# A change to a kernel

A Trainium2 kernel in raw Bass for eight cores. Each change is traced through the code before it is run; then its result is given, and at the end why.

## The inputs

From the reference program:

~~~python
kernel_name = 'mk_conv_seq_d4_conv_nchw384_r4_48164e'
~~~

The reference program's inputs, by name, type and shape, before any split over the cores:

~~~text
x: float32 [16, 96, 16, 16]
L0_conv_norm1_w: float32 [96]
L0_conv_norm2_w: float32 [96]
L0_conv_w_qkv: float32 [96, 288]
L0_conv_b_qkv: float32 [288]
L0_conv_w_proj: float32 [96, 96]
L0_conv_b_proj: float32 [96]
L0_conv_w_mlp1: float32 [96, 384]
L0_conv_b_mlp1: float32 [384]
L0_conv_w_mlp2: float32 [384, 96]
L0_conv_b_mlp2: float32 [96]
L1_conv_weight: float32 [96, 1, 3, 3]
L1_conv_bias: float32 [96]
L2_conv_W1: float32 [8, 96]
L2_conv_W2_1: float32 [8, 12]
L2_conv_W2_2: float32 [8]
L2_conv_W3: float32 [8, 96]
L2_conv_Wfc: float32 [96, 24]
L3_conv_g1: float32 [96]
L3_conv_b1: float32 [96]
L3_conv_Wc: float32 [96, 16, 3, 3]
L3_conv_g2: float32 [96]
L3_conv_b2: float32 [96]
L3_conv_w_fc1: float32 [96, 384]
L3_conv_b_fc1: float32 [384]
L3_conv_w_fc2: float32 [384, 96]
L3_conv_b_fc2: float32 [96]
~~~

## The kernel

This version passes the check below. Parts that the changes do not touch are left out, as marked.

~~~python
from contextlib import ExitStack
import numpy as np
import concourse.bass as bass
from concourse import mybir
F32 = mybir.dt.float32
F32R = mybir.dt.float32r
I32 = mybir.dt.int32
ALU = mybir.AluOpType
ACT = mybir.ActivationFunctionType
AX = mybir.AxisListType
CORES = 8
BATCH, DIM, SIDE = 16, 96, 16
IMGS = BATCH // CORES
PIX = SIDE * SIDE
HEADS, WIN, SHIFT = 8, 8, 4
HD = DIM // HEADS
WTOK = WIN * WIN
WSIDE = SIDE // WIN
NWIN = WSIDE * WSIDE
HPAIRS = HEADS // 2
DVE_KEYS, ACT_KEYS = (3, 1), (2, 3)
HROWS = 32
OUTR = HPAIRS * HROWS
HID = 4 * DIM
MT = HID // 128
GROUPS = 6
GC = DIM // GROUPS
ITERS = 25
EPS = 1e-6
LN_EPS = 1e-5
TINY = 2.0 ** -60
INV_EPS = float(np.float32(1.0) / np.float32(EPS))
RANK = 8
GROWS = 32
PAIRS = GROUPS // 2
PCH = 2 * GC
SLOTS = 4
HALF = SLOTS * GC
BLK = SIDE // 2
OUTER = BLK + 1
PADW = SIDE + 2
BCOL = BLK * BLK
OCOL = OUTER * OUTER
PIXELS = [(r, c) for r in range(2) for c in range(2)]
NEAR = [(dy, dx) for dy in range(2) for dx in range(2)]
FACTOR_GROUPS = ((0, 1), (2, 3), (4, 5))
RATIO_GROUPS = ((0, 2), (1, 3), (4, 5))
FACTOR_PLACE = {g: (c, h) for c, pair in enumerate(FACTOR_GROUPS) for h, g in enumerate(pair)}
RATIO_PLACE = {g: (c, h) for c, pair in enumerate(RATIO_GROUPS) for h, g in enumerate(pair)}
FOUR, TWO = slice(0, 2), slice(2, 3)
PARTS = (FOUR, TWO)
PART_GROUPS = ((0, 1, 2, 3), (4, 5))
SCALE = float(HD) ** -0.5
UNROLL = ((0, SHIFT, SIDE - SHIFT), (SIDE - SHIFT, 0, SHIFT))
FIX = 2.0 ** -16
BOUND = 2.0 ** 15
WMIN = 2.0 ** -14
SQRT2 = float(np.float32(np.sqrt(2.0)))
LN_EXP_SET, SIGMOID_SET, GELU_SET = 6, 2, 10
V_N1, V_N2, V_BQ, V_BK, V_BV, V_BPROJ, V_BM2, V_L1B, V_G2, V_B2, V_BF2, V_W21 = range(12)
V_L1W = 12
V_W1 = V_L1W + 9
V_W3 = V_W1 + GROWS
V_BM1 = V_W3 + GROWS
# ... lines 65 to 67 left out
V_HM = V_B1 + 1
V_PM = V_HM + GROWS
V_GS = V_PM + PAIRS
V_N = V_GS + 1
C_ID = 0
C_SLOT = C_ID + 128
C_RECROW = C_SLOT + 2 * PCH
C_RECCOL = C_RECROW + 128
C_COLMASK = C_RECCOL + 128
C_PLACE = C_COLMASK + PAIRS * GC
C_PLACEONE = C_PLACE + GC + GROUPS * PCH
C_BACK = C_PLACEONE + 3 * GC
C_HEADS = C_BACK + SLOTS * PCH
C_CENTRE = C_HEADS + HROWS
C_N = C_CENTRE + DIM
# ... lines 83 to 110 left out
def program(nc, t):
    ctx = ExitStack()
    with ctx:
        def sb(name, shape, dt=F32):
            return ctx.enter_context(nc.sbuf_tensor(name, shape, dt))
        image = [ctx.enter_context(nc.psum_tensor(f"image{j}", [128, PAIRS, 512], F32)) for j in range(IMGS)]
        bank = [image[i // PAIRS][:, i % PAIRS] for i in range(IMGS * PAIRS)]
        bank += [ctx.enter_context(nc.psum_tensor(f"sums{j}", [128, 512], F32))[:, :] for j in range(IMGS)]
        vec = sb("vec", [128, V_N])
        con = sb("con", [128, C_N])
        wrow = sb("wrow", [DIM, GC * 9])
        wqkv = sb("wqkv", [DIM, 3 * DIM])
# ... lines 123 to 134 left out
        def place(g, c):
            at = C_PLACE + GC + g * PCH - c * GC
            return con[0:DIM, at:at + PCH]
        def place_sum(c):
            at = C_PLACEONE + GC - c * GC
            return con[0:DIM, at:at + PCH]
        def back(s):
            return con[:, C_BACK + s * PCH:C_BACK + s * PCH + PCH]
        def v(col, n=1, rows=DIM):
            return vec[0:rows, col:col + n]
        xw = sb("xw", [DIM, IMGS, PIX])
        x = sb("x", [DIM, IMGS, PIX])
        xn = sb("xn", [DIM, IMGS, PIX])
        sq = sb("sq", [DIM, IMGS, PIX])
        qs = sb("qs", [DIM, IMGS, PIX])
        ks = sb("ks", [DIM, IMGS, PIX])
        kb = sb("kb", [DIM, IMGS, HEADS, PIX])
        vb = sb("vb", [128, IMGS, NWIN, OUTR])
        sx = sb("sx", [128, IMGS * 2, HEADS, WTOK])
        mx = sb("mx", [128, IMGS * 2, HEADS])
        rsum = sb("rsum", [OUTR, IMGS, PIX])
        pbias = sb("pbias", [DIM, 1])
        bk_heads = sb("bk_heads", [DIM, HEADS])
        pt = sb("pt", [128, IMGS * 2, HPAIRS, 128])
        ao = sb("ao", [OUTR, IMGS, PIX])
        hid = sb("hid", [128, IMGS, MT, PIX])
# ... lines 161 to 202 left out
        names = """ld_xw ld_x ld_vec ld_wqkv ld_wrow ld_con ld_w96 ld_w128 ld_wfc out_done mean_made vb_zero xq_zero tap w_tot
            ld_band
            a_sq a_var a_ln a_rs a_xn w_fold w_inv w_sums w_rec w_abs w_norm m1_fold
            b_qk b_kn b_qn b_v b_q b_kh b_kb b_ka b_kp b_va b_s b_mx b_sub b_exp b_pt b_pta b_ptd b_sums b_ln b_rs b_o b_ao b_pb b_pbs b_pr b_h
            c_sq c_var c_ln c_rs c_xn d_f1 d_g d_f2 d_x1 d_clip d_int d_gt d_qn d_hi d_lo diag_made
            f_c f_y f_pool g_mm g_cmb g_log g_lgs f_s
            h_c h_zc h_sq h_sq_act h_var h_ln h_rs h_g h_xm h_sum h_put h_s1 h_s1r h_nx h_init rec0 r0
# ... lines 210 to 212 left out
        S = {n: ctx.enter_context(nc.semaphore(n)) for n in names}
        block = ctx.enter_context(nc.Block())
        def tokens(w):
            return slice(w * WTOK, w * WTOK + WTOK)
        def full(a):
            return a[tuple(slice(None) for _ in a.shape)]
        def made_values(j, e):
            return bank[VAL[j]][64 * e:64 * e + 64, 0:NWIN * DIM // 2].rearrange("p (w g s) -> p w g s", w=NWIN, g=HPAIRS)
        def own_values(j, e):
            return vb[64 * e:64 * e + 64, j].rearrange("p w (g s) -> p w g s", g=HPAIRS)[:, :, :, e * HD:e * HD + HD]
        def pixels(tile, j):
            return tile[:, j].rearrange("p r c -> p (r c)")
        def half_parts(h):
            return slice(h * HALF, h * HALF + HALF)
        def parity(tile, j, row, col):
            return tile[:, j].rearrange("p (i r k c) -> p i r k c", r=2, k=BLK, c=2)[:, :, row, :, col]
        def outer(cols, dy, dx):
            return cols.rearrange("p (i k) -> p i k", i=OUTER)[:, dy:dy + BLK, dx:dx + BLK]
        def square(cols):
            return cols.rearrange("p (i k) -> p i k", i=BLK)
        def recon_of(j, chunks):
            return image[j][:, chunks, 0:OCOL]
        def corr_of(j, chunks):
            return image[j][:, chunks, 0:BCOL]
        QK, VAL, SCORE, PROB, OUT, SUMS, PROJ, WTOT = (0, 1), (2, 3), (4, 5, 6, 7), (0, 1, 2, 3), (4, 6), (5, 7), (0, 1), 6
        VAR_A, VAR_C = (6, 7), (0, 2)
        F1, F2 = ((1, 3, 4), (6, 7, 0)), (5, 6)
        TAPS, GATE, BIAS = (5, 4), 7, 5
        LN1, PUT, PUT_SUM = (3, 4), (5, 6), (7, 3)
        SUM = (6, 7)
        BACK, LN2 = (0, 3), (1, 4)
        K1, K2, FILL = ((2, 0, 6), (5, 3, 7)), (1, 4), 2
        sums = [bank[SUM[j]][:, 0:BCOL] for j in range(IMGS)]
        def sums_over(j, chunks):
            return sums[j].unsqueeze(1).to_broadcast([128, chunks.stop - chunks.start, BCOL])
        def load_functions(act, which):
            act.add_instruction(mybir.InstLoadActFuncSet(act_func_set_id=which, name=nc.get_next_instruction_name(),
                                                         engine=mybir.EngineType.Activation))
        @block.sync
        def _(sp):
            def load(dst, src):
                sp.dma_start(full(dst), full(t[src])).then_inc(S["ld_" + src], 16)
            load(xw, "xw")
            load(vec, "vec")
            sp.wait_ge(S["ld_xw"], 16)
            sp.wait_ge(S["ld_wqkv"], 16)
            sp.wait_ge(S["ld_vec"], 16)
            load(wrow, "wrow")
            load(con, "con")
            load(band, "band")
            load(w128, "w128")
            load(x, "x")
            load(w96, "w96")
            load(wfc, "wfc")
            for j in range(IMGS):
                sp.wait_ge(S["k_out"], j + 1)
                sp.dma_start(t["out"][:, j], out_t[:, j]).then_inc(S["out_done"], 16)
            sp.wait_ge(S["out_done"], 32)
        @block.gpsimd
        def _(pool):
            nc.gpsimd.memset(vb[:, :, :, :], 0.0).then_inc(S["vb_zero"], 1)
            for tile in (xq_high, xq_low):
                nc.gpsimd.memset(tile[:, :, :, :].bitcast(F32), 0.0).then_inc(S["xq_zero"], 1)
            nc.gpsimd.memset(hf[:, :, :, :], 1.0 / DIM).then_inc(S["h_init"], 1)
            pool.wait_ge(S["ld_vec"], 16)
            for j in range(IMGS):
                pool.wait_ge(S["b_kn"], j + 1)
                for h in range(DVE_KEYS[j] + ACT_KEYS[j], HEADS):
                    nc.gpsimd.tensor_scalar(kb[:, j, h, :], ks[:, j, :], v(V_BK), v(V_HM + h), ALU.add, ALU.mult).then_inc(S["b_kp"], 1)
            pool.wait_ge(S["ld_con"], 16)
            pool.wait_ge(S["w_inv"], 1)
            nc.gpsimd.tensor_scalar(wcol[:, :], col_mask, wsum[:, 1:2], 0.0, ALU.mult, ALU.add).then_inc(S["w_sums"], 1)
            nc.gpsimd.tensor_scalar(wpair[:, :], v(V_PM, PAIRS), wsum[:, 1:2], 0.0, ALU.mult, ALU.add).then_inc(S["w_sums"], 1)
            pool.wait_ge(S["w_rec"], 1)
            for c in range(PAIRS):
                pool.wait_ge(S["w_abs"], 2 * c + 2)
                w_in = band[:, 1, c].rearrange("p n o -> p (n o)")
                at = PAIRS * GC + c
                nc.gpsimd.tensor_scalar(w_in, w_in, wrec[:, at:at + 1], 0.0, ALU.mult, ALU.add).then_inc(S["w_norm"], 1)
                w_out = band[:, 0, c].rearrange("p n (s o) -> p (n s) o", o=GC)
                nc.gpsimd.tensor_tensor(w_out, w_out, wrec[:, c * GC:c * GC + GC].unsqueeze(1)
                                        .to_broadcast([128, len(NEAR) * SLOTS, GC]), ALU.mult).then_inc(S["w_norm"], 1)
            pool.wait_ge(S["h_g"], 2)
            nc.gpsimd.tensor_scalar(zx[:, 1], zx[:, 1], v(V_B1), EPS, ALU.add, ALU.max).then_inc(S["h_xm"], 1)
        @block.scalar
        def _(act):
            act.dma_start(full(wqkv), full(t["wqkv"])).then_inc(S["ld_wqkv"], 16)
            load_functions(act, LN_EXP_SET)
            def log_exp(y_out, src, bias, scale, logs, done, n):
                nc.scalar.activation(y_out, src, ACT.Ln, bias=bias).then_inc(S[logs], 1)
                act.wait_ge(S[logs], n)
                nc.scalar.activation(y_out, y_out, ACT.Exp, scale=scale).then_inc(S[done], 1)
            act.wait_ge(S["ld_vec"], 16)
            for j in range(IMGS):
                act.wait_ge(S["a_var"], j + 1)
                log_exp(sq[:, j, :], bank[VAR_A[j]][0:DIM, 0:PIX], EPS, -0.5, "a_ln", "a_rs", j + 1)
            def queries(j):
                act.wait_ge(S["b_qn"], j + 1)
                nc.scalar.activation(qs[:, j, :], qs[:, j, :], ACT.Identity, bias=v(V_BQ)).then_inc(S["b_q"], 1)
            def keys(j):
                act.wait_ge(S["b_kn"], j + 1)
                for h in range(DVE_KEYS[j], DVE_KEYS[j] + ACT_KEYS[j]):
                    nc.scalar.activation(kb[:, j, h, :], ks[:, j, :], ACT.Identity, scale=v(V_HM + h), bias=bk_heads[:, h:h + 1]
                                         ).then_inc(S["b_ka"], 1)
            act.wait_ge(S["b_kh"], 1)
            for j in range(IMGS):
                queries(j)
                keys(j)
            def exps(k):
                act.wait_ge(S["b_sub"], k + 1)
                nc.scalar.activation(sx[:, k], sx[:, k], ACT.Exp, scale=SCALE).then_inc(S["b_exp"], 1)
            def transposed(k):
                act.wait_ge(S["b_pt"], k + 1)
                nc.scalar.copy(pt[:, k].rearrange("p h n -> p (h n)"), bank[PROB[k]][:, :]).then_inc(S["b_pta"], 1)
            def values(j):
                act.wait_ge(S["b_v"], j + 1)
                for e in range(2):
                    nc.scalar.copy(own_values(j, e), made_values(j, e)).then_inc(S["b_va"], 1)
            def reciprocal_sums(j):
                act.wait_ge(S["b_sums"], j + 1)
                log_exp(rsum[:, j, :], bank[SUMS[j]][0:OUTR, 0:PIX], 0.0, -1.0, "b_ln", "b_rs", j + 1)
            exps(0)
            act.wait_ge(S["vb_zero"], 1)
            values(0)
            values(1)
            exps(1)
            transposed(0)
            exps(2)
            exps(3)
            act.wait_ge(S["w_tot"], 1)
            nc.scalar.copy(wrec[:, :], bank[WTOT][:, PIX:PIX + PAIRS * GC + PAIRS]).then_inc(S["w_rec"], 1)
            reciprocal_sums(0)
            reciprocal_sums(1)
            for j in range(IMGS):
                act.wait_ge(S["b_h"], j + 1)
                nc.scalar.square(sq[:, j, :], x[:, j, :]).then_inc(S["c_sq"], 1)
            for j in range(IMGS):
                act.wait_ge(S["c_var"], j + 1)
# ... lines 351 to 358 left out
            def high(j):
                act.wait_ge(S["d_qn"], (j + 1) * 4)
                act.wait_ge(S["xq_zero"], 2)
                nc.scalar.mul(xq_high[:, j, 1:1 + SIDE, 1:1 + SIDE], qn[:, j], FIX).then_inc(S["d_hi"], 1)
            high(0)
            high(1)
            def convolved(j):
                act.wait_ge(S["f_c"], j + 1)
                nc.scalar.activation(y[:, j], bank[TAPS[j]][0:DIM, 0:PIX], ACT.Identity,
                                     bias=l1b[:, 3:4], accum_out=pooled[:, 0, j:j + 1]).then_inc(S["f_y"], 1)
            def gated(j):
                act.wait_ge(S["g_lgs"], j + 1)
                nc.scalar.activation(zs[:, j], y[:, j], ACT.Sigmoid, bias=lgs[:, j:j + 1]
                                     ).then_inc(S["f_s"], 1)
# ... lines 373 to 402 left out
            def centred_square(h):
                act.wait_ge(S["j_c"], h + 1)
                nc.scalar.square(sq2[:, h, :], bank[LN2[h]][0:DIM, 0:PIX]).then_inc(S["j_sq"], 1)
            def log_variance(h):
                act.wait_ge(S["j_var"], h + 1)
                nc.scalar.activation(sq2[:, h, :], bank[LN2[h]][0:DIM, PIX:2 * PIX], ACT.Ln, bias=LN_EPS).then_inc(S["j_ln"], 1)
            def inverse_deviation(h):
                act.wait_ge(S["j_ln"], h + 1)
                nc.scalar.activation(sq2[:, h, :], sq2[:, h, :], ACT.Exp, scale=-0.5).then_inc(S["j_rs"], 1)
            centred_square(0)
            centred_square(1)
# ... lines 414 to 424 left out
        def _(dve):
            link_sem = ctx.enter_context(nc.semaphore("dve_link"))
            count = [0]
            def link(ins):
                count[0] += 1
                ins.then_inc(link_sem, 1)
                dve.wait_ge(link_sem, count[0])
            nc.vector.memset(mean_mat, 1.0 / DIM).then_inc(S["mean_made"], 1)
            dve.wait_ge(S["ld_xw"], 16)
            for j in range(IMGS):
                nc.vector.tensor_tensor(sq[:, j, :], xw[:, j, :], xw[:, j, :], ALU.mult).then_inc(S["a_sq"], 1)
            dve.wait_ge(S["ld_vec"], 16)
            dve.wait_ge(S["ld_wqkv"], 16)
            nc.vector.tensor_scalar(wqkv[:, :], wqkv[:, :], v(V_N1), None, ALU.mult).then_inc(S["w_fold"], 1)
            dve.wait_ge(S["ld_wrow"], 16)
            link(nc.vector.scalar_tensor_tensor(out=wabs[:, :], in0=wrow[:, :], scalar=-1.0, in1=wrow[:, :], op0=ALU.mult, op1=ALU.max))
            link(nc.vector.tensor_reduce(wsum[:, 0:1], wabs[:, :], AX.X, ALU.add))
            link(nc.vector.tensor_scalar(wsum[:, 0:1], wsum[:, 0:1], EPS, None, ALU.max))
            nc.vector.reciprocal(wsum[:, 1:2], wsum[:, 0:1]).then_inc(S["w_inv"], 1)
            nc.vector.tensor_scalar(bk_heads[:, :], v(V_HM, HEADS), v(V_BK), None, ALU.mult).then_inc(S["b_kh"], 1)
            def scaled(j):
                dve.wait_ge(S["a_rs"], j + 1)
                dve.wait_ge(S["b_qk"], j + 1)
                for tile, at, done in ((ks, PIX, "b_kn"), (qs, 0, "b_qn")):
                    nc.vector.tensor_tensor(tile[:, j, :], bank[QK[j]][0:DIM, at:at + PIX], sq[:, j, :], ALU.mult).then_inc(S[done], 1)
            def keys(j):
                dve.wait_ge(S["b_kn"], j + 1)
                for h in range(DVE_KEYS[j]):
                    ins = nc.vector.tensor_scalar(kb[:, j, h, :], ks[:, j, :], v(V_BK), v(V_HM + h), ALU.add, ALU.mult)
                ins.then_inc(S["b_kb"], 1)
            def for_values(j):
                nc.vector.tensor_tensor(xn[:, j, :], xw[:, j, :], sq[:, j, :], ALU.mult).then_inc(S["a_xn"], 1)
            scaled(0)
            keys(0)
            for_values(0)
            scaled(1)
            keys(1)
            for_values(1)
            def maxima(k):
                s3 = bank[SCORE[k]][:, :].rearrange("p (h n) -> p h n", h=HEADS)
                dve.wait_ge(S["b_s"], k + 1)
                nc.vector.tensor_reduce(mx[:, k, :], s3, AX.X, ALU.max).then_inc(S["b_mx"], 1)
                dve.wait_ge(S["b_mx"], k + 1)
                nc.vector.tensor_tensor(sx[:, k], s3, mx[:, k, :].unsqueeze(2).to_broadcast([128, HEADS, WTOK]),
                                        ALU.subtract).then_inc(S["b_sub"], 1)
            maxima(0)
            maxima(1)
            maxima(2)
            maxima(3)
            def transposed(k):
                dve.wait_ge(S["b_pt"], k + 1)
                nc.vector.tensor_copy(pt[:, k].rearrange("p h n -> p (h n)"), bank[PROB[k]][:, :]).then_inc(S["b_ptd"], 1)
            transposed(1)
            transposed(2)
            transposed(3)
            def absolute_weights(c, m):
                w = band[:, m, c].rearrange("p n o -> p (n o)").bitcast(I32)
                nc.vector.tensor_scalar(w, w, 0x7FFFFFFF, None, ALU.bitwise_and).then_inc(S["w_abs"], 1)
            def after(n):
                dve.wait_ge(S["tap"], n)
            def over_sums(j):
                dve.wait_ge(S["b_o"], j + 1)
                dve.wait_ge(S["b_rs"], j + 1)
                nc.vector.tensor_tensor(ao[:, j, :], bank[OUT[j]][0:OUTR, 0:PIX], rsum[:, j, :], ALU.mult).then_inc(S["b_ao"], 1)
            def attention_residual(j):
                dve.wait_ge(S["b_pr"], j + 1)
                nc.vector.scalar_tensor_tensor(out=x[:, j, :], in0=bank[PROJ[j]][0:DIM, 0:PIX], scalar=pbias[:, :],
                                               in1=x[:, j, :], op0=ALU.add, op1=ALU.add).then_inc(S["b_h"], 1)
            w9, absw, man, pw, up, sg = vec[0:DIM, V_L1W:V_L1W + 9], *(l1w[:, k, :] for k in range(5))
            nc.vector.scalar_tensor_tensor(out=absw, in0=w9, scalar=-1.0, in1=w9, op0=ALU.mult, op1=ALU.max).then_inc(S["tap"], 1)
            nc.vector.tensor_scalar(man, w9, 0.0, None, ALU.is_gt).then_inc(S["tap"], 1)
            nc.vector.tensor_scalar(sg, w9, 0.0, None, ALU.is_lt).then_inc(S["tap"], 1)
            dve.wait_ge(S["ld_band"], 16)
            absolute_weights(0, 1)
            after(3)
            nc.vector.tensor_scalar(absw, absw, WMIN, 1.0, ALU.max, ALU.min).then_inc(S["tap"], 1)
            nc.vector.tensor_tensor(sg, man, sg, ALU.subtract).then_inc(S["tap"], 1)
            absolute_weights(0, 0)
            after(5)
            nc.vector.tensor_scalar(l1i[:, 0, :], absw.bitcast(I32), 0x7FFFFF, 0x3F800000, ALU.bitwise_and, ALU.bitwise_or).then_inc(S["tap"], 1)
            nc.vector.tensor_scalar(l1i[:, 1, :], absw.bitcast(I32), 0x7F800000, None, ALU.bitwise_and).then_inc(S["tap"], 1)
            absolute_weights(1, 1)
            after(7)
            nc.vector.tensor_scalar(up, l1i[:, 0, :].bitcast(F32), SQRT2, 1.0, ALU.is_gt, ALU.add).then_inc(S["tap"], 1)
            dve.wait_ge(S["b_pb"], 1)
            nc.vector.tensor_tensor(pbias[:, :], bank[PROJ[0]][0:DIM, PIX:PIX + 1], v(V_BPROJ), ALU.add).then_inc(S["b_pbs"], 1)
            over_sums(0)
            after(8)
# ... lines 513 to 515 left out
            dve.wait_ge(S["ld_x"], 16)
            dve.wait_ge(S["b_pbs"], 1)
            attention_residual(0)
            after(9)
            nc.vector.tensor_tensor(pw, pw, sg, ALU.mult).then_inc(S["tap"], 1)
            attention_residual(1)
            dve.wait_ge(S["ld_w96"], 16)
            nc.vector.tensor_scalar(wm1, wm1, v(V_N2), None, ALU.mult).then_inc(S["m1_fold"], 1)
            dve.wait_ge(S["k_bias"], 1)
            nc.vector.tensor_tensor(bf1[:, :], bank[BIAS][:, 0:MT], v(V_BF1, MT, 128), ALU.add).then_inc(S["k_bf"], 1)
            absolute_weights(2, 1)
            absolute_weights(2, 0)
# ... lines 528 to 533 left out
            def diagonal(k):
                return nc.vector.tensor_scalar(diag[:, k, :], con[0:DIM, C_ID:C_ID + DIM], pw[:, k:k + 1], None, ALU.mult)
# ... lines 536 to 550 left out
            def residual(j):
                dve.wait_ge(S["d_f2"], j + 1)
                nc.vector.scalar_tensor_tensor(out=x1[:, j, :], in0=bank[F2[j]][0:DIM, 0:PIX], scalar=v(V_BM2), in1=x[:, j, :],
                                               op0=ALU.add, op1=ALU.add).then_inc(S["d_x1"], 1)
            def clip(j):
                dve.wait_ge(S["d_x1"], j + 1)
                nc.vector.tensor_scalar(x1[:, j, :], x1[:, j, :], -BOUND, BOUND - 1, ALU.max, ALU.min).then_inc(S["d_clip"], 1)
            def to_int(j):
                dve.wait_ge(S["d_clip"], j + 1)
                nc.vector.tensor_scalar(qi[:, j, :], x1[:, j, :], 1.0 / FIX, None, ALU.mult).then_inc(S["d_int"], 1)
# ... lines 561 to 587 left out
            def first_reciprocal(c):
                dve.wait_ge(S["rec0"], 1)
                nc.vector.reciprocal(r0[:, c], image[0][:, c, 0:OCOL]).then_inc(S["r0"], 1)
# ... lines 591 to 594 left out
            def combined(j):
                dve.wait_ge(S["g_mm"], j + 1)
                nc.vector.tensor_scalar(cmb[:, j:j + 1], bank[GATE][0:3 * GROWS, j:j + 1], v(V_GS), None, ALU.mult).then_inc(S["g_cmb"], 1)
            def logits(j):
                dve.wait_ge(S["g_log"], j + 1)
                nc.vector.tensor_copy(lgs[:, j:j + 1], bank[GATE][0:DIM, 8 + j:9 + j]).then_inc(S["g_lgs"], 1)
# ... lines 601 to 630 left out
            def tagged(j, part):
                return PARTS[part], ("four", "two")[part] + str(j)
# ... lines 633 to 699 left out
            for j in range(IMGS):
                dve.wait_ge(S["j_back"], j + 1)
                nc.vector.tensor_tensor(z2[:, j], bank[BACK[j]][0:DIM, 0:PIX], zs[:, j], ALU.add).then_inc(S["j_z2"], 1)
            for h in range(IMGS):
                dve.wait_ge(S["j_rs"], h + 1)
                nc.vector.tensor_tensor(yn[:, h, :], bank[LN2[h]][0:DIM, 0:PIX], sq2[:, h, :], ALU.mult).then_inc(S["j_yn"], 1)
            for h in range(2):
                dve.wait_ge(S["j_c"], h + 1)
                nc.vector.tensor_scalar(z2[:, h, :], z2[:, h, :], v(V_BF2), None, ALU.add).then_inc(S["j_zb"], 1)
            for h in range(2):
                dve.wait_ge(S["k_f2"], h + 1)
                dve.wait_ge(S["j_zb"], h + 1)
                nc.vector.tensor_tensor(out_t[:, h, :], bank[K2[h]][0:DIM, 0:PIX], z2[:, h, :], ALU.add).then_inc(S["k_out"], 1)
        @block.tensor
        def _(pe):
            def keep_busy(products, b, at=0):
                zeros = nc.const_aps.tensor(0.0, [128, 128], F32)
                for _ in range(products):
                    nc.tensor.matmul(bank[b][0:32, at:at + 128], zeros[:, 0:32], zeros, start=True, stop=True)
            keep_busy(9, 4)
            pe.wait_ge(S["mean_made"], 1)
            def mean_square(j):
                pe.wait_ge(S["a_sq"], j + 1)
                nc.tensor.matmul(bank[VAR_A[j]][0:DIM, 0:PIX], mean_mat, sq[:, j, :], start=True, stop=True).then_inc(S["a_var"], 1)
            def project(j):
                if j == 0:
                    pe.wait_ge(S["w_fold"], 1)
                xf = xw[:, j, :]
                nc.tensor.matmul(bank[QK[j]][0:DIM, PIX:2 * PIX], wqkv[:, DIM:2 * DIM], xf, start=True, stop=True)
                nc.tensor.matmul(bank[QK[j]][0:DIM, 0:PIX], wqkv[:, 0:DIM], xf, start=True, stop=True).then_inc(S["b_qk"], 1)
            def project_values(j):
                pe.wait_ge(S["a_xn"], j + 1)
                wv = wqkv[:, 2 * DIM:3 * DIM].rearrange("p (g e s) -> p g e s", g=HPAIRS, e=2)
                for w in range(NWIN):
                    for e in range(2):
                        at = w * DIM // 2
                        mm = nc.tensor.matmul(bank[VAL[j]][64 * e:64 * e + 64, at:at + DIM // 2], xn[:, j, tokens(w)], wv[:, :, e, :],
                                              start=True, stop=True)
                mm.then_inc(S["b_v"], 1)
            def scores(k):
                j, p = divmod(k, 2)
                pe.wait_ge(S["b_q"], j + 1)
                pe.wait_ge(S["b_kb"], j + 1)
                pe.wait_ge(S["b_ka"], sum(ACT_KEYS[0:j + 1]))
                pe.wait_ge(S["b_kp"], sum(HEADS - a - b for a, b in zip(DVE_KEYS[0:j + 1], ACT_KEYS)))
                for n in range(2):
                    w = 2 * p + n
                    mm = nc.tensor.matmul(bank[SCORE[k]][64 * n:64 * n + 64, :], qs[:, j, tokens(w)], kb[:, j, :, tokens(w)],
                                          start=True, stop=True)
                mm.then_inc(S["b_s"], 1)
            def transpose(k):
                pe.wait_ge(S["b_exp"], k + 1)
                probs = sx[:, k].rearrange("p h n -> p (h n)")
                for hp in range(HPAIRS):
                    mm = nc.tensor.transpose(bank[PROB[k]][:, hp * 128:hp * 128 + 128], probs[:, hp * 128:hp * 128 + 128], ident)
                mm.then_inc(S["b_pt"], 1)
            def attend_sums(k):
                j, p = divmod(k, 2)
                if k == 0:
                    pe.wait_ge(S["b_pta"], 1)
                else:
                    pe.wait_ge(S["b_ptd"], k)
                out = bank[SUMS[j]][:, 0:PIX].rearrange("p (u r z c) -> p u z r c", u=WSIDE, r=WIN, z=WSIDE)
                for hp in range(HPAIRS):
                    rows = slice(hp * HROWS, hp * HROWS + HROWS)
                    mm = nc.tensor.matmul(out[rows, p], head_ones, pt[:, k, hp, :].rearrange("p (z r c) -> p z r c", z=WSIDE, r=WIN),
                                          start=True, stop=True)
                if p:
                    mm.then_inc(S["b_sums"], 1)
            def attend_values(k):
                j, p = divmod(k, 2)
                out = bank[OUT[j]][:, 0:PIX].rearrange("p (u r z c) -> p u z r c", u=WSIDE, r=WIN, z=WSIDE)
                for n in range(2):
                    for hp in range(HPAIRS):
                        rows = slice(hp * HROWS, hp * HROWS + HROWS)
                        mm = nc.tensor.matmul(out[rows, p, n], vb[:, j, 2 * p + n, rows],
                                              pt[:, k, hp, n * WTOK:n * WTOK + WTOK].rearrange("p (r c) -> p r c", r=WIN),
                                              start=True, stop=True)
                if p:
                    mm.then_inc(S["b_o"], 1)
            def project_out(j):
                pe.wait_ge(S["b_ao"], j + 1)
                nc.tensor.matmul(bank[PROJ[j]][0:DIM, 0:PIX], wproj, ao[:, j, :], start=True, stop=True).then_inc(S["b_pr"], 1)
            for j in range(IMGS):
                mean_square(j)
                project(j)
            keep_busy(9, 4)
            scores(0)
            scores(1)
            project_values(0)
            project_values(1)
            scores(2)
            scores(3)
            pe.wait_ge(S["ld_con"], 16)
            transpose(0)
            transpose(1)
            pe.wait_ge(S["b_va"], 2 * IMGS)
            attend_sums(0)
            attend_values(0)
            transpose(2)
            pe.wait_ge(S["w_sums"], 2)
            at = PIX + PAIRS * GC
            nc.tensor.matmul(bank[WTOT][:, PIX:at], rec_col, wcol[:, :], start=True, stop=True)
            nc.tensor.matmul(bank[WTOT][:, at:at + PAIRS], rec_row, wpair[:, :], start=True, stop=True).then_inc(S["w_tot"], 1)
            transpose(3)
            attend_sums(1)
            attend_values(1)
            pe.wait_ge(S["ld_w128"], 16)
            nc.tensor.matmul(bank[PROJ[0]][0:DIM, PIX:PIX + 1], wproj, v(V_BV, 1, OUTR), start=True, stop=True).then_inc(S["b_pb"], 1)
            pe.wait_ge(S["w_rec"], 1)
            attend_sums(2)
# ... lines 811 to 820 left out
            for j in range(IMGS):
                pe.wait_ge(S["c_sq"], j + 1)
                nc.tensor.matmul(bank[VAR_C[j]][0:DIM, 0:PIX], mean_mat, sq[:, j, :], start=True, stop=True).then_inc(S["c_var"], 1)
                keep_busy((0, 4)[j], SCORE[3])
            pe.wait_ge(S["m1_fold"], 1)
            def expand(j, m):
                nc.tensor.matmul(bank[F1[j][m]][:, 0:PIX], wm1[:, m * 128:m * 128 + 128], xn[:, j, :],
                                 start=True, stop=True).then_inc(S["d_f1"], 1)
            def contract(j, m):
                pe.wait_ge(S["d_g"], j * MT + m + 1)
                return nc.tensor.matmul(bank[F2[j]][0:DIM, 0:PIX], wm2[:, m, :], hid[:, j, m, :], start=(m == 0), stop=(m == MT - 1))
# ... lines 832 to 844 left out
            mm.then_inc(S["d_f2"], 1)
            def reconstruction(j, part, taken=None):
                for n, (dy, dx) in enumerate(NEAR):
                    for k, g in enumerate(PART_GROUPS[part]):
# ... lines 849 to 896 left out
            def cleared(b, n):
                nc.tensor.matmul(bank[b][:, 0:n], zeros, con[:, 0:n], start=True, stop=True)
# ... lines 899 to 905 left out
            def gate_logits(j):
                pe.wait_ge(S["g_cmb"], j + 1)
                nc.tensor.matmul(bank[GATE][0:DIM, 8 + j:9 + j], wfc[:, :], cmb[:, j:j + 1], start=True, stop=True).then_inc(S["g_log"], 1)
            def centred(j):
                pe.wait_ge(S["f_s"], j + 1)
                nc.tensor.matmul(bank[LN1[j]][0:DIM, 0:PIX], centre_mat, zs[:, j], start=True, stop=True).then_inc(S["h_c"], 1)
            def variance(j):
                pe.wait_ge(S[("h_sq_act", "h_sq")[j]], 1)
                nc.tensor.matmul(bank[LN1[j]][0:DIM, PIX:2 * PIX], mean_mat, zq[:, j], start=True, stop=True).then_inc(S["h_var"], 1)
# ... lines 915 to 975 left out
            def sums_of_image_1():
                factor_sums(1, 1, True, False)
                factor_sums(1, 0, False, True)
# ... lines 979 to 1001 left out
            def centred_sum(h):
                pe.wait_ge(S["j_z2"], h + 1)
                nc.tensor.matmul(bank[LN2[h]][0:DIM, 0:PIX], centre_mat, z2[:, h, :], start=True, stop=True).then_inc(S["j_c"], 1)
            def squares_mean(h):
                pe.wait_ge(S["j_sq"], h + 1)
                nc.tensor.matmul(bank[LN2[h]][0:DIM, PIX:2 * PIX], mean_mat, sq2[:, h, :], start=True, stop=True).then_inc(S["j_var"], 1)
            def widen(h, m):
                nc.tensor.matmul(bank[K1[h][m]][:, 0:PIX], wf1[:, m * 128:m * 128 + 128], yn[:, h, :], start=True, stop=True
                                 ).then_inc(S["k_f1"], 1)
            def narrow(h, m):
                pe.wait_ge(S["k_g"], h * MT + m + 1)
                return nc.tensor.matmul(bank[K2[h]][0:DIM, 0:PIX], wf2[:, m, :], hid2[:, h, m, :], start=(m == 0), stop=(m == MT - 1))
# ... lines 1014 to 1038 left out
def core_arrays(a):
    vec, con = shape_constants()
    def col(c, arr):
        arr = np.asarray(arr)
        arr = arr.reshape(arr.shape[0], -1)
        vec[0:arr.shape[0], c:c + arr.shape[1]] = arr
    def head_rows(arr):
        rows = np.zeros((HPAIRS, HROWS, arr.shape[1]), np.float32)
        rows[:, 0:2 * HD] = arr.reshape(HPAIRS, 2 * HD, arr.shape[1])
        return rows.reshape(OUTR, arr.shape[1])
    bqkv = a["L0_conv_b_qkv"]
    for c, arr in ((V_N1, a["L0_conv_norm1_w"]), (V_N2, a["L0_conv_norm2_w"]), (V_BQ, bqkv[0:DIM]), (V_BK, bqkv[DIM:2 * DIM]),
                   (V_BV, head_rows(bqkv[2 * DIM:, None])), (V_BPROJ, a["L0_conv_b_proj"]), (V_BM2, a["L0_conv_b_mlp2"]),
                   (V_L1B, a["L1_conv_bias"]), (V_G1, a["L3_conv_g1"]), (V_B1, a["L3_conv_b1"]),
                   (V_G2, a["L3_conv_g2"]), (V_B2, a["L3_conv_b2"]), (V_BF2, a["L3_conv_b_fc2"]),
# ... lines 1054 to 1078 left out
def kernel(**inputs):
# ... lines 1080 to 1088 left out
    for core in range(CORES):
# ... lines 1090 to 1094 left out
    t = {k[3:]: nc.dram_tensor(k, val.shape, mybir.dt.from_np(val.dtype), kind="ExternalInput").ap()
         for k, val in maps[0].items()}
    t["out"] = nc.dram_tensor("out_0", (DIM, IMGS, PIX), F32, kind="ExternalOutput").ap()
# ... lines 1098 to 1100 left out
    return np.ascontiguousarray(np.concatenate(each, axis=0))
~~~

## The check

Each version is built for the chip and then run in the instruction-level simulator with its race detector on. The run must end, and the outputs must be finite and agree with the reference within bounds. A version can fail by a data race, a semaphore race, a deadlock, NaN or inf, wrong values, a read of memory that it has not written, or a refusal by the build. The simulator fills memory that was never written with NaN and refuses most reads of bytes that still belong to an earlier tile. The race detector takes semaphore waits and drains, with what follows from them, as order. Queue order serves between TensorE's matmuls and transposes, except in the row-tile case below; on another engine it does not order a compute instruction's write after an earlier compute instruction's read, whatever the distance. It also counts as data races, when nothing orders them, two engines on one PSUM bank and 32-partition quadrant, reads included; two matmuls from different row tiles of one tiling mode into one bank and quadrant; and two Pool instructions in which different Q7 cores both read or both write the same 16 partitions, the cores being counted from each operand's start partition. A wait on an engine's compute instruction covers its earlier compute instructions. Most reads of SBUF or PSUM bytes last written under another tensor's name are refused, padding included.

## Change 1, to the kernel above

~~~diff
--- before.py
+++ after.py
@@ -18,7 +18,7 @@
 WSIDE = SIDE // WIN
 NWIN = WSIDE * WSIDE
 HPAIRS = HEADS // 2
-DVE_KEYS, ACT_KEYS = (3, 1), (2, 3)
+QUARTER = HEADS // 2
 HROWS = 32
 OUTR = HPAIRS * HROWS
 HID = 4 * DIM
@@ -57,8 +57,9 @@
 WMIN = 2.0 ** -14
 SQRT2 = float(np.float32(np.sqrt(2.0)))
 LN_EXP_SET, SIGMOID_SET, GELU_SET = 6, 2, 10
-V_N1, V_N2, V_BQ, V_BK, V_BV, V_BPROJ, V_BM2, V_L1B, V_G2, V_B2, V_BF2, V_W21 = range(12)
-V_L1W = 12
+V_N1, V_N2, V_BV, V_BPROJ, V_BM2, V_L1B, V_G2, V_B2, V_BF2, V_W21 = range(10)
+V_BQ, V_BK = 10, 12
+V_L1W = 14
 V_W1 = V_L1W + 9
 V_W3 = V_W1 + GROWS
 V_BM1 = V_W3 + GROWS
@@ -113,9 +114,9 @@
     with ctx:
         def sb(name, shape, dt=F32):
             return ctx.enter_context(nc.sbuf_tensor(name, shape, dt))
-        image = [ctx.enter_context(nc.psum_tensor(f"image{j}", [128, PAIRS, 512], F32)) for j in range(IMGS)]
-        bank = [image[i // PAIRS][:, i % PAIRS] for i in range(IMGS * PAIRS)]
-        bank += [ctx.enter_context(nc.psum_tensor(f"sums{j}", [128, 512], F32))[:, :] for j in range(IMGS)]
+        psum = ctx.enter_context(nc.psum_tensor("psum", [128, 8, 512], F32))
+        bank = [psum[:, i] for i in range(8)]
+        image = [psum[:, j * PAIRS:j * PAIRS + PAIRS] for j in range(IMGS)]
         vec = sb("vec", [128, V_N])
         con = sb("con", [128, C_N])
         wrow = sb("wrow", [DIM, GC * 9])
@@ -146,15 +147,13 @@
         x = sb("x", [DIM, IMGS, PIX])
         xn = sb("xn", [DIM, IMGS, PIX])
         sq = sb("sq", [DIM, IMGS, PIX])
-        qs = sb("qs", [DIM, IMGS, PIX])
-        ks = sb("ks", [DIM, IMGS, PIX])
-        kb = sb("kb", [DIM, IMGS, HEADS, PIX])
+        wqk = sb("wqk", [DIM, 2 * HEADS, HROWS])
+        qk = sb("qk", [128, IMGS, 4, PIX])
         vb = sb("vb", [128, IMGS, NWIN, OUTR])
         sx = sb("sx", [128, IMGS * 2, HEADS, WTOK])
         mx = sb("mx", [128, IMGS * 2, HEADS])
         rsum = sb("rsum", [OUTR, IMGS, PIX])
         pbias = sb("pbias", [DIM, 1])
-        bk_heads = sb("bk_heads", [DIM, HEADS])
         pt = sb("pt", [128, IMGS * 2, HPAIRS, 128])
         ao = sb("ao", [OUTR, IMGS, PIX])
         hid = sb("hid", [128, IMGS, MT, PIX])
@@ -203,7 +202,7 @@
         names = """ld_xw ld_x ld_vec ld_wqkv ld_wrow ld_con ld_w96 ld_w128 ld_wfc out_done mean_made vb_zero xq_zero tap w_tot
             ld_band
             a_sq a_var a_ln a_rs a_xn w_fold w_inv w_sums w_rec w_abs w_norm m1_fold
-            b_qk b_kn b_qn b_v b_q b_kh b_kb b_ka b_kp b_va b_s b_mx b_sub b_exp b_pt b_pta b_ptd b_sums b_ln b_rs b_o b_ao b_pb b_pbs b_pr b_h
+            wqk_zero wv_fold b_qk b_qkd b_qka b_v b_vd b_va b_s b_mx b_sub b_exp b_pt b_pta b_ptd b_sums b_ln b_rs b_o b_ao b_pb b_pbs b_pr b_h
             c_sq c_var c_ln c_rs c_xn d_f1 d_g d_f2 d_x1 d_clip d_int d_gt d_qn d_hi d_lo diag_made
             f_c f_y f_pool g_mm g_cmb g_log g_lgs f_s
             h_c h_zc h_sq h_sq_act h_var h_ln h_rs h_g h_xm h_sum h_put h_s1 h_s1r h_nx h_init rec0 r0
@@ -234,8 +233,9 @@
             return image[j][:, chunks, 0:OCOL]
         def corr_of(j, chunks):
             return image[j][:, chunks, 0:BCOL]
-        QK, VAL, SCORE, PROB, OUT, SUMS, PROJ, WTOT = (0, 1), (2, 3), (4, 5, 6, 7), (0, 1, 2, 3), (4, 6), (5, 7), (0, 1), 6
-        VAR_A, VAR_C = (6, 7), (0, 2)
+        QK, VAL, SCORE, PROB, OUT, SUMS, PROJ, WTOT = ((4, 5, 6, 7), (5, 6, 7, 4)), (4, 5), (0, 4), (0, 1, 2, 3), (4, 6), (5, 7), (0, 1), 6
+        VAR_A, VAR_C = (0, 1), (0, 2)
+        PARTS_OF_QK = (2, 0, 3, 1)
         F1, F2 = ((1, 3, 4), (6, 7, 0)), (5, 6)
         TAPS, GATE, BIAS = (5, 4), 7, 5
         LN1, PUT, PUT_SUM = (3, 4), (5, 6), (7, 3)
@@ -270,15 +270,12 @@
             sp.wait_ge(S["out_done"], 32)
         @block.gpsimd
         def _(pool):
+            nc.gpsimd.memset(wqk[:, :, :], 0.0).then_inc(S["wqk_zero"], 1)
             nc.gpsimd.memset(vb[:, :, :, :], 0.0).then_inc(S["vb_zero"], 1)
             for tile in (xq_high, xq_low):
                 nc.gpsimd.memset(tile[:, :, :, :].bitcast(F32), 0.0).then_inc(S["xq_zero"], 1)
             nc.gpsimd.memset(hf[:, :, :, :], 1.0 / DIM).then_inc(S["h_init"], 1)
             pool.wait_ge(S["ld_vec"], 16)
-            for j in range(IMGS):
-                pool.wait_ge(S["b_kn"], j + 1)
-                for h in range(DVE_KEYS[j] + ACT_KEYS[j], HEADS):
-                    nc.gpsimd.tensor_scalar(kb[:, j, h, :], ks[:, j, :], v(V_BK), v(V_HM + h), ALU.add, ALU.mult).then_inc(S["b_kp"], 1)
             pool.wait_ge(S["ld_con"], 16)
             pool.wait_ge(S["w_inv"], 1)
             nc.gpsimd.tensor_scalar(wcol[:, :], col_mask, wsum[:, 1:2], 0.0, ALU.mult, ALU.add).then_inc(S["w_sums"], 1)
@@ -306,37 +303,34 @@
             for j in range(IMGS):
                 act.wait_ge(S["a_var"], j + 1)
                 log_exp(sq[:, j, :], bank[VAR_A[j]][0:DIM, 0:PIX], EPS, -0.5, "a_ln", "a_rs", j + 1)
-            def queries(j):
-                act.wait_ge(S["b_qn"], j + 1)
-                nc.scalar.activation(qs[:, j, :], qs[:, j, :], ACT.Identity, bias=v(V_BQ)).then_inc(S["b_q"], 1)
-            def keys(j):
-                act.wait_ge(S["b_kn"], j + 1)
-                for h in range(DVE_KEYS[j], DVE_KEYS[j] + ACT_KEYS[j]):
-                    nc.scalar.activation(kb[:, j, h, :], ks[:, j, :], ACT.Identity, scale=v(V_HM + h), bias=bk_heads[:, h:h + 1]
-                                         ).then_inc(S["b_ka"], 1)
-            act.wait_ge(S["b_kh"], 1)
-            for j in range(IMGS):
-                queries(j)
-                keys(j)
+            def heads_copy(j, n):
+                act.wait_ge(S["b_qk"], 4 * j + n + 1)
+                part = PARTS_OF_QK[n]
+                bias = (V_BQ, V_BK)[part // 2] + part % 2
+                nc.scalar.activation(qk[:, j, part], bank[QK[j][n]][:, 0:PIX], ACT.Identity, bias=v(bias, 1, 128)).then_inc(S["b_qka"], 1)
             def exps(k):
                 act.wait_ge(S["b_sub"], k + 1)
                 nc.scalar.activation(sx[:, k], sx[:, k], ACT.Exp, scale=SCALE).then_inc(S["b_exp"], 1)
             def transposed(k):
                 act.wait_ge(S["b_pt"], k + 1)
                 nc.scalar.copy(pt[:, k].rearrange("p h n -> p (h n)"), bank[PROB[k]][:, :]).then_inc(S["b_pta"], 1)
-            def values(j):
-                act.wait_ge(S["b_v"], j + 1)
+            def values_of_image_1():
+                act.wait_ge(S["vb_zero"], 1)
+                act.wait_ge(S["b_v"], 2)
                 for e in range(2):
-                    nc.scalar.copy(own_values(j, e), made_values(j, e)).then_inc(S["b_va"], 1)
+                    nc.scalar.copy(own_values(1, e), made_values(1, e)).then_inc(S["b_va"], 1)
             def reciprocal_sums(j):
                 act.wait_ge(S["b_sums"], j + 1)
                 log_exp(rsum[:, j, :], bank[SUMS[j]][0:OUTR, 0:PIX], 0.0, -1.0, "b_ln", "b_rs", j + 1)
+            heads_copy(0, 0)
+            heads_copy(0, 2)
+            for n in range(4):
+                heads_copy(1, n)
+            values_of_image_1()
             exps(0)
-            act.wait_ge(S["vb_zero"], 1)
-            values(0)
-            values(1)
             exps(1)
             transposed(0)
+            transposed(1)
             exps(2)
             exps(3)
             act.wait_ge(S["w_tot"], 1)
@@ -435,38 +429,40 @@
                 nc.vector.tensor_tensor(sq[:, j, :], xw[:, j, :], xw[:, j, :], ALU.mult).then_inc(S["a_sq"], 1)
             dve.wait_ge(S["ld_vec"], 16)
             dve.wait_ge(S["ld_wqkv"], 16)
-            nc.vector.tensor_scalar(wqkv[:, :], wqkv[:, :], v(V_N1), None, ALU.mult).then_inc(S["w_fold"], 1)
+            dve.wait_ge(S["wqk_zero"], 1)
+            nc.vector.tensor_scalar(wqk[:, :, 0:HD], wqkv[:, 0:2 * DIM].rearrange("p (h s) -> p h s", h=2 * HEADS), v(V_N1), None, ALU.mult
+                                    ).then_inc(S["w_fold"], 1)
+            nc.vector.tensor_scalar(wqkv[:, 2 * DIM:3 * DIM], wqkv[:, 2 * DIM:3 * DIM], v(V_N1), None, ALU.mult).then_inc(S["wv_fold"], 1)
+            def normalised(j):
+                dve.wait_ge(S["a_rs"], j + 1)
+                nc.vector.tensor_tensor(xn[:, j, :], xw[:, j, :], sq[:, j, :], ALU.mult).then_inc(S["a_xn"], 1)
+            def heads_copy(n):
+                dve.wait_ge(S["b_qk"], n + 1)
+                part = PARTS_OF_QK[n]
+                bias = (V_BQ, V_BK)[part // 2] + part % 2
+                nc.vector.tensor_scalar(qk[:, 0, part], bank[QK[0][n]][:, 0:PIX], v(bias, 1, 128), None, ALU.add).then_inc(S["b_qkd"], 1)
+            normalised(0)
+            normalised(1)
             dve.wait_ge(S["ld_wrow"], 16)
             link(nc.vector.scalar_tensor_tensor(out=wabs[:, :], in0=wrow[:, :], scalar=-1.0, in1=wrow[:, :], op0=ALU.mult, op1=ALU.max))
             link(nc.vector.tensor_reduce(wsum[:, 0:1], wabs[:, :], AX.X, ALU.add))
             link(nc.vector.tensor_scalar(wsum[:, 0:1], wsum[:, 0:1], EPS, None, ALU.max))
             nc.vector.reciprocal(wsum[:, 1:2], wsum[:, 0:1]).then_inc(S["w_inv"], 1)
-            nc.vector.tensor_scalar(bk_heads[:, :], v(V_HM, HEADS), v(V_BK), None, ALU.mult).then_inc(S["b_kh"], 1)
-            def scaled(j):
-                dve.wait_ge(S["a_rs"], j + 1)
-                dve.wait_ge(S["b_qk"], j + 1)
-                for tile, at, done in ((ks, PIX, "b_kn"), (qs, 0, "b_qn")):
-                    nc.vector.tensor_tensor(tile[:, j, :], bank[QK[j]][0:DIM, at:at + PIX], sq[:, j, :], ALU.mult).then_inc(S[done], 1)
-            def keys(j):
-                dve.wait_ge(S["b_kn"], j + 1)
-                for h in range(DVE_KEYS[j]):
-                    ins = nc.vector.tensor_scalar(kb[:, j, h, :], ks[:, j, :], v(V_BK), v(V_HM + h), ALU.add, ALU.mult)
-                ins.then_inc(S["b_kb"], 1)
-            def for_values(j):
-                nc.vector.tensor_tensor(xn[:, j, :], xw[:, j, :], sq[:, j, :], ALU.mult).then_inc(S["a_xn"], 1)
-            scaled(0)
-            keys(0)
-            for_values(0)
-            scaled(1)
-            keys(1)
-            for_values(1)
+            heads_copy(1)
+            heads_copy(3)
+            dve.wait_ge(S["vb_zero"], 1)
+            dve.wait_ge(S["b_v"], 1)
+            for e in range(2):
+                nc.vector.tensor_copy(own_values(0, e), made_values(0, e)).then_inc(S["b_vd"], 1)
             def maxima(k):
-                s3 = bank[SCORE[k]][:, :].rearrange("p (h n) -> p h n", h=HEADS)
-                dve.wait_ge(S["b_s"], k + 1)
-                nc.vector.tensor_reduce(mx[:, k, :], s3, AX.X, ALU.max).then_inc(S["b_mx"], 1)
+                j, p = divmod(k, 2)
+                s4 = psum[:, SCORE[j]:SCORE[j] + QUARTER, p * 128:p * 128 + 128].rearrange("p g (e n) -> p g e n", e=2)
+                m4 = mx[:, k, :].rearrange("p (g e) -> p g e", e=2)
+                dve.wait_ge(S["b_s"], j + 1)
+                nc.vector.tensor_reduce(m4, s4, AX.X, ALU.max).then_inc(S["b_mx"], 1)
                 dve.wait_ge(S["b_mx"], k + 1)
-                nc.vector.tensor_tensor(sx[:, k], s3, mx[:, k, :].unsqueeze(2).to_broadcast([128, HEADS, WTOK]),
-                                        ALU.subtract).then_inc(S["b_sub"], 1)
+                nc.vector.tensor_tensor(sx[:, k].rearrange("p (g e) n -> p g e n", e=2), s4,
+                                        m4.unsqueeze(3).to_broadcast([128, QUARTER, 2, WTOK]), ALU.subtract).then_inc(S["b_sub"], 1)
             maxima(0)
             maxima(1)
             maxima(2)
@@ -474,9 +470,7 @@
             def transposed(k):
                 dve.wait_ge(S["b_pt"], k + 1)
                 nc.vector.tensor_copy(pt[:, k].rearrange("p h n -> p (h n)"), bank[PROB[k]][:, :]).then_inc(S["b_ptd"], 1)
-            transposed(1)
             transposed(2)
-            transposed(3)
             def absolute_weights(c, m):
                 w = band[:, m, c].rearrange("p n o -> p (n o)").bitcast(I32)
                 nc.vector.tensor_scalar(w, w, 0x7FFFFFFF, None, ALU.bitwise_and).then_inc(S["w_abs"], 1)
@@ -496,6 +490,7 @@
             nc.vector.tensor_scalar(sg, w9, 0.0, None, ALU.is_lt).then_inc(S["tap"], 1)
             dve.wait_ge(S["ld_band"], 16)
             absolute_weights(0, 1)
+            transposed(3)
             after(3)
             nc.vector.tensor_scalar(absw, absw, WMIN, 1.0, ALU.max, ALU.min).then_inc(S["tap"], 1)
             nc.vector.tensor_tensor(sg, man, sg, ALU.subtract).then_inc(S["tap"], 1)
@@ -721,32 +716,27 @@
             def mean_square(j):
                 pe.wait_ge(S["a_sq"], j + 1)
                 nc.tensor.matmul(bank[VAR_A[j]][0:DIM, 0:PIX], mean_mat, sq[:, j, :], start=True, stop=True).then_inc(S["a_var"], 1)
-            def project(j):
-                if j == 0:
-                    pe.wait_ge(S["w_fold"], 1)
-                xf = xw[:, j, :]
-                nc.tensor.matmul(bank[QK[j]][0:DIM, PIX:2 * PIX], wqkv[:, DIM:2 * DIM], xf, start=True, stop=True)
-                nc.tensor.matmul(bank[QK[j]][0:DIM, 0:PIX], wqkv[:, 0:DIM], xf, start=True, stop=True).then_inc(S["b_qk"], 1)
+            def project(j, n):
+                part = PARTS_OF_QK[n]
+                heads = wqk[:, part * QUARTER:part * QUARTER + QUARTER].rearrange("p h s -> p (h s)")
+                nc.tensor.matmul(bank[QK[j][n]][:, 0:PIX], heads, xn[:, j, :], start=True, stop=True).then_inc(S["b_qk"], 1)
             def project_values(j):
-                pe.wait_ge(S["a_xn"], j + 1)
-                wv = wqkv[:, 2 * DIM:3 * DIM].rearrange("p (g e s) -> p g e s", g=HPAIRS, e=2)
+                wv = wqkv[:, 2 * DIM:3 * DIM].rearrange("p (e g s) -> p g e s", g=HPAIRS, e=2)
                 for w in range(NWIN):
                     for e in range(2):
                         at = w * DIM // 2
                         mm = nc.tensor.matmul(bank[VAL[j]][64 * e:64 * e + 64, at:at + DIM // 2], xn[:, j, tokens(w)], wv[:, :, e, :],
                                               start=True, stop=True)
                 mm.then_inc(S["b_v"], 1)
-            def scores(k):
-                j, p = divmod(k, 2)
-                pe.wait_ge(S["b_q"], j + 1)
-                pe.wait_ge(S["b_kb"], j + 1)
-                pe.wait_ge(S["b_ka"], sum(ACT_KEYS[0:j + 1]))
-                pe.wait_ge(S["b_kp"], sum(HEADS - a - b for a, b in zip(DVE_KEYS[0:j + 1], ACT_KEYS)))
-                for n in range(2):
-                    w = 2 * p + n
-                    mm = nc.tensor.matmul(bank[SCORE[k]][64 * n:64 * n + 64, :], qs[:, j, tokens(w)], kb[:, j, :, tokens(w)],
-                                          start=True, stop=True)
-                mm.then_inc(S["b_s"], 1)
+            def scores(j, e):
+                for p in range(2):
+                    for n in range(2):
+                        for g in range(QUARTER):
+                            rows, w = slice(g * HROWS, g * HROWS + HROWS), 2 * p + n
+                            at = p * 128 + e * WTOK
+                            mm = nc.tensor.matmul(bank[SCORE[j] + g][64 * n:64 * n + 64, at:at + WTOK], qk[rows, j, e, tokens(w)],
+                                                  qk[rows, j, 2 + e, tokens(w)], start=True, stop=True, skip_group_check=True)
+                return mm
             def transpose(k):
                 pe.wait_ge(S["b_exp"], k + 1)
                 probs = sx[:, k].rearrange("p h n -> p (h n)")
@@ -755,10 +745,10 @@
                 mm.then_inc(S["b_pt"], 1)
             def attend_sums(k):
                 j, p = divmod(k, 2)
-                if k == 0:
-                    pe.wait_ge(S["b_pta"], 1)
+                if k < 2:
+                    pe.wait_ge(S["b_pta"], k + 1)
                 else:
-                    pe.wait_ge(S["b_ptd"], k)
+                    pe.wait_ge(S["b_ptd"], k - 1)
                 out = bank[SUMS[j]][:, 0:PIX].rearrange("p (u r z c) -> p u z r c", u=WSIDE, r=WIN, z=WSIDE)
                 for hp in range(HPAIRS):
                     rows = slice(hp * HROWS, hp * HROWS + HROWS)
@@ -780,28 +770,46 @@
             def project_out(j):
                 pe.wait_ge(S["b_ao"], j + 1)
                 nc.tensor.matmul(bank[PROJ[j]][0:DIM, 0:PIX], wproj, ao[:, j, :], start=True, stop=True).then_inc(S["b_pr"], 1)
-            for j in range(IMGS):
-                mean_square(j)
-                project(j)
-            keep_busy(9, 4)
-            scores(0)
-            scores(1)
+            mean_square(0)
+            mean_square(1)
+            pe.wait_ge(S["w_fold"], 1)
+            pe.wait_ge(S["a_xn"], 1)
+            for n in range(4):
+                project(0, n)
+            pe.wait_ge(S["wv_fold"], 1)
+            pe.wait_ge(S["b_qka"], 1)
             project_values(0)
+            pe.wait_ge(S["b_qkd"], 1)
+            scores(0, 0)
+            pe.wait_ge(S["a_xn"], 2)
+            project(1, 0)
+            pe.wait_ge(S["b_qka"], 2)
+            pe.wait_ge(S["b_qkd"], 2)
+            scores(0, 1).then_inc(S["b_s"], 1)
+            project(1, 1)
+            project(1, 2)
+            pe.wait_ge(S["b_vd"], 2)
+            project(1, 3)
+            pe.wait_ge(S["b_qka"], 3)
             project_values(1)
-            scores(2)
-            scores(3)
+            keep_busy(4, SCORE[1] + 2)
+            pe.wait_ge(S["b_qka"], 6)
+            pe.wait_ge(S["b_va"], 2)
+            scores(1, 0)
+            scores(1, 1).then_inc(S["b_s"], 1)
             pe.wait_ge(S["ld_con"], 16)
+            pe.wait_ge(S["b_sub"], 2)
             transpose(0)
             transpose(1)
-            pe.wait_ge(S["b_va"], 2 * IMGS)
+            transpose(2)
+            pe.wait_ge(S["b_sub"], 2 * IMGS)
             attend_sums(0)
             attend_values(0)
-            transpose(2)
+            transpose(3)
             pe.wait_ge(S["w_sums"], 2)
             at = PIX + PAIRS * GC
             nc.tensor.matmul(bank[WTOT][:, PIX:at], rec_col, wcol[:, :], start=True, stop=True)
             nc.tensor.matmul(bank[WTOT][:, at:at + PAIRS], rec_row, wpair[:, :], start=True, stop=True).then_inc(S["w_tot"], 1)
-            transpose(3)
             attend_sums(1)
             attend_values(1)
             pe.wait_ge(S["ld_w128"], 16)
@@ -821,7 +829,7 @@
             for j in range(IMGS):
                 pe.wait_ge(S["c_sq"], j + 1)
                 nc.tensor.matmul(bank[VAR_C[j]][0:DIM, 0:PIX], mean_mat, sq[:, j, :], start=True, stop=True).then_inc(S["c_var"], 1)
-                keep_busy((0, 4)[j], SCORE[3])
+                keep_busy((0, 4)[j], 7)
             pe.wait_ge(S["m1_fold"], 1)
             def expand(j, m):
                 nc.tensor.matmul(bank[F1[j][m]][:, 0:PIX], wm1[:, m * 128:m * 128 + 128], xn[:, j, :],
@@ -1044,10 +1052,14 @@
         vec[0:arr.shape[0], c:c + arr.shape[1]] = arr
     def head_rows(arr):
         rows = np.zeros((HPAIRS, HROWS, arr.shape[1]), np.float32)
-        rows[:, 0:2 * HD] = arr.reshape(HPAIRS, 2 * HD, arr.shape[1])
+        rows[:, 0:2 * HD] = arr.reshape(2, HPAIRS, HD, arr.shape[1]).transpose(1, 0, 2, 3).reshape(HPAIRS, 2 * HD, arr.shape[1])
         return rows.reshape(OUTR, arr.shape[1])
+    def quarters(arr):
+        rows = np.zeros((2, QUARTER, HROWS), np.float32)
+        rows[:, :, 0:HD] = arr.reshape(2, QUARTER, HD)
+        return rows.reshape(2, 128).T
     bqkv = a["L0_conv_b_qkv"]
-    for c, arr in ((V_N1, a["L0_conv_norm1_w"]), (V_N2, a["L0_conv_norm2_w"]), (V_BQ, bqkv[0:DIM]), (V_BK, bqkv[DIM:2 * DIM]),
+    for c, arr in ((V_N1, a["L0_conv_norm1_w"]), (V_N2, a["L0_conv_norm2_w"]), (V_BQ, quarters(bqkv[0:DIM])), (V_BK, quarters(bqkv[DIM:2 * DIM])),
                    (V_BV, head_rows(bqkv[2 * DIM:, None])), (V_BPROJ, a["L0_conv_b_proj"]), (V_BM2, a["L0_conv_b_mlp2"]),
                    (V_L1B, a["L1_conv_bias"]), (V_G1, a["L3_conv_g1"]), (V_B1, a["L3_conv_b1"]),
                    (V_G2, a["L3_conv_g2"]), (V_B2, a["L3_conv_b2"]), (V_BF2, a["L3_conv_b_fc2"]),
~~~

### Trace

1. The diff, hunk by hunk.
- Constants: `DVE_KEYS, ACT_KEYS` go, `QUARTER = 4` comes; `V_BQ, V_BK = 10, 12` take two columns each and `V_L1W = 14`.
- PSUM: one tensor `psum` [128, 8, 512]; `bank[i]` and `image[j]` become views of it.
- SBUF: `qs`, `ks`, `kb`, `bk_heads` go; `wqk` [96, 16, 32] and `qk` [128, 2, 4, 256] come.
- Semaphores: `wqk_zero wv_fold b_qkd b_qka b_vd` come; the `b_kn b_qn b_q b_kh b_kb b_ka b_kp` set goes.
- Bank map: `QK = ((4,5,6,7),(5,6,7,4))`, `VAL = (4,5)`, `SCORE = (0,4)`, `VAR_A = (0,1)`, and `PARTS_OF_QK = (2,0,3,1)`.
- Pool: a memset of `wqk`; the key loop goes.
- ACT: `heads_copy`, `values_of_image_1`, `transposed(1)`.
- DVE: weight fold into `wqk`, `normalised`, `heads_copy`, values of image 0, 4-D `maxima`, `transposed(3)` moved.
- PE: `project(j, n)`, row-tiled `scores(j, e)`, new order and waits, `keep_busy(4, SCORE[1] + 2)`; the later `keep_busy` names bank 7 directly.
- Host: `head_rows` pairs heads g and g+4; `quarters` lays out the biases.

2. Constants and host layout. `range(10)` matches ten names. `quarters` returns [128, 2], so the biases fill columns 10-11 and 12-13, and `V_L1W` starts at 14. Row 32g+s of column e holds head 4e+g. In `wqk`, part 0 covers heads 0-3 and part 1 heads 4-7, each on 32 columns, so projected partition 32g+s is the same head. The values use `(e g s)`, `sx` stores (g, e), and `head_rows` places (e, g) into group g. These agree.

3. Does any wait still name a removed semaphore? The printed PE, ACT, DVE and Pool lines that waited on `b_kn`, `b_q`, `b_kb`, `b_ka`, `b_kp` and `b_kh` are all removed with their blocks. No orphan appears in the printed code.

4. First use of `wqk`. Pool does `memset(wqk[:, :, :], 0.0).then_inc(S["wqk_zero"], 1)`; DVE waits `wqk_zero` 1 and writes columns 0:12 of each head; PE waits `w_fold` 1. All 32 columns are written before `project(0, 0)`. `xn` of image 0 is covered by `a_xn` 1, and of image 1 by `a_xn` 2 before `project(1, 0)`.

5. `VAR_A` banks 0 and 1 against `scores(0, 0)`, which writes banks 0-3. ACT reads bank 1 with Ln for j=1 before `heads_copy(0, 0)` in its queue. PE waits `b_qka` 1 first, and a wait on an engine's compute instruction covers its earlier compute instructions. Ordered.

6. Row tiles of `scores`. For g=0..3, rows 32g:32g+32 write bank `SCORE[j] + g`, partitions 64n:64n+64. Only row tile g ever writes bank `SCORE[j] + g` in that mode. The Trainium skill's PSUM page says `first_mm` clears bits and not data, so the repeated `start=True` into disjoint columns of one bank leaves the earlier scores in place. Start partitions 0/32/64/96 are legal tile positions. The inputs: e=0 needs parts 0 and 2, which are `b_qkd` 1 and `b_qka` 1; e=1 needs parts 1 and 3, which are `b_qkd` 2 and `b_qka` 2. Both pairs are waited for.

7. Bank reuse by the projections, in PE order.
- `project(0, n)` fills banks 4, 5, 6, 7. ACT reads 4 (`b_qka` 1) and 6 (`b_qka` 2); DVE reads 5 (`b_qkd` 1) and 7 (`b_qkd` 2).
- `project_values(0)` into bank 4: `b_qka` 1 is waited.
- `project(1, 0)` into bank 5: `b_qkd` 1 is waited.
- `project(1, 1)` into bank 6: `b_qka` 2 is waited. `project(1, 2)` into bank 7: `b_qkd` 2 is waited.
- `project(1, 3)` into bank 4, where DVE copied the values of image 0: `b_vd` 2 is waited.
- `project_values(1)` into bank 5, read by ACT `heads_copy(1, 0)`: `b_qka` 3 is waited.

8. Next on PE is `keep_busy(4, SCORE[1] + 2)`. `SCORE[1] + 2` is 6. The function writes `bank[b][0:32, at:at + 128]` with `at=0`, that is bank 6, partitions 0-31, columns 0-127. Has the last reader of bank 6 finished? `QK[1][1]` is 6, so `project(1, 1)` put the image-1 queries (part 0) there. ACT reads them in `heads_copy(1, 1)`: `bank[QK[j][n]][:, 0:PIX]`, all 128 partitions, columns 0-255.

9. Counting `b_qka`: `heads_copy(0, 0)` gives 1, `(0, 2)` gives 2, `(1, 0)` gives 3, `(1, 1)` gives 4, `(1, 2)` gives 5, `(1, 3)` gives 6. Before `keep_busy` the last PE wait on ACT is `pe.wait_ge(S["b_qka"], 3)`, which covers `(1, 0)` only. The wait for 6 comes after: `keep_busy(4, SCORE[1] + 2)` and then `pe.wait_ge(S["b_qka"], 6)`.

10. Could the other direction give order? `heads_copy(1, 1)` waits `b_qk` 6, which `project(1, 1)` gives. That matmul is before `keep_busy`, and `keep_busy` increments nothing. DVE's `b_vd` 2 says nothing about ACT's `(1, 1)`. So the ACT read of bank 6 and the four PE writes to its quadrant 0 have no ordering edge. The bytes overlap too: zeros would replace queries of head 0 of image 1. The PSUM page of the Trainium skill lists a TensorE write against a ScalarE read on one bank × quadrant as `PSUM_COLLISION`, and the hardware does not arbitrate.

11. Remaining places. `scores(1, *)` into banks 4-7 follows `b_qka` 6 and `b_va` 2. `transpose(0..2)` into banks 0-2 follows `b_sub` 2, which releases the image-0 score banks. `attend_sums(0)` into bank 5 and `attend_values(0)` into bank 4 follow `b_sub` 4. `b_pta` reaches 2 and `b_ptd` reaches 2, matching `k + 1` for k<2 and `k - 1` for k of 2 or 3.

12. Deadlock check: DVE `transposed(2)` needs `b_pt` 3, and PE issues `transpose(2)` before its `b_sub` 4 wait. ACT `exps(2)` follows `transposed(1)`, whose transpose needs only `exps(1)`. DVE's `maxima(2)` and `maxima(3)` need `b_s` 2 alone. No cycle shows. `maxima` takes one PSUM tensor operand, with `m4` in SBUF, which VectorE permits.

13. Weighing. Left-out functions such as `gate` and `factor_sums` are not judged. Build legality shows no fault in the printed lines. The unordered pair of steps 8-10 stands whatever the timing: PE writes bank 6 quadrant 0 while ACT `heads_copy(1, 1)` may still read it. Wrong values from zeroed queries are only possible and depend on the schedule. The forecast is a data race at that `keep_busy`.

Verdict before the run: it fails with a data race (chance of passing: 4 in 100).

### Result

The version failed with a data race.

~~~text
PsumBankConflict: PSUM bank conflict (core 0): PE WRITE(psum) and the earlier Activation READ(psum) both use PSUM bank 6, partitions 0-31, and nothing orders them: the earlier instruction is Activation instruction #9 and engine PE is only synchronized with Activation instructions through #8.
Prior Instruction I-113 : ACT Activation wait:S[b_qk]>=6 out=[dt.float32@qk_set+1024:[[2048, 128], [1, 256]]] in=[dt.float32@psum_set+3072:[[4096, 128], [1, 256]], dt.float32@vec_set+10:[[131, 128], [1, 1]], 1, 0] func=ActivationFunctionType.Identity  update:S[b_qka]++1
Current Instruction I-2084 :  PE Matmult out=[dt.float32@psum_set+3072:[[4096, 32], [1, 128]]] in=[dt.float32@const-float32-0.0_set:[[1, 128], [0, 128]], dt.float32@const-float32-0.0_set:[[1, 128], [0, 32]]] start_tensor_calc=True stop_tensor_calc=True tile_size=(128, 32) tile_position=(0, 0) 
~~~

## Trying a fix

Steps 8 to 10 found this. Activation instruction #9, waiting `S[b_qk]>=6`, is `heads_copy(1, 1)`; PE, synchronized only through #8, had waited for `b_qka` 3. The bank 6 write in `keep_busy(4, SCORE[1] + 2)` needs count 4, which leaves it filling time before count 6.

~~~diff
--- before.py
+++ after.py
@@ -793,4 +793,5 @@
             pe.wait_ge(S["b_qka"], 3)
             project_values(1)
+            pe.wait_ge(S["b_qka"], 4)
             keep_busy(4, SCORE[1] + 2)
             pe.wait_ge(S["b_qka"], 6)
~~~

Count 4 of `b_qka` is given by `heads_copy(1, 1)`, so the only reader of bank 6 is done before the zeros land, and `scores(1, ...)` later overwrites them with `start=True`. The wait cannot deadlock: that copy needs only `b_qk` 6, already issued by PE. No other bank is free at this point. The main risk is a second fault hidden so far, in the new orders or in left-out lines; the printed ones recount cleanly. Chance of passing: 87 in 100.

The patched version passed the check.

The run confirms that `b_qka` 4 orders the filler after `heads_copy(1, 1)`; the patched version was not run on a chip. It cures the race with no more order than needed and keeps the change, giving up only the filler's overlap with that copy. "the only reader of bank 6" is too wide: `heads_copy(0, 2)` reads it earlier and `maxima(2)` later. No printed line shows the slip elsewhere.

## Why change 1 failed

The Trainium skill's PSUM page gives the rule: two engines on one bank and quadrant need an order. Before the change, `keep_busy(9, 4)` filled bank 4 ahead of that bank's first reader, so it needed no wait. A chip could be harmed: the colliding read may return wrong data, and the zeros overlap columns 0-127 of the image-1 queries on partitions 0-31, which hold head 0 alone. Whether the timing would coincide is not run.

The trace in hindsight. The forecast was right, and by the right cause: steps 8 to 10 decided it, and they hold. Step 13 named zeroed queries only as a possible consequence of the same pair, not as a second fault. The patched version's pass shows that, in the simulator, the order and bank reuse of steps 5 to 7 and 11, the row tiles of step 6 and the absence of a cycle in step 12 hold.

To carry over. When filler matmuls like `keep_busy` are placed on a PSUM bank in a reordered schedule, find the earlier accesses by other engines to the bank and quadrants it writes, under every alias (`QK[1][1]` and `SCORE[1] + 2` are both 6), and check that the waits before the filler order it after each of them.
